# A change to a kernel

A Trainium2 kernel in raw Bass. Each change is traced through the code before it is run; then its result is given, and at the end why.

## The inputs

From the reference program:

~~~python
kernel_name = 'mk_gnn_preln_d4_gnn_r8_937a58'
~~~

The reference program's inputs, by name, type and shape:

~~~text
x: float32 [6250, 128]
src: int32 [100000]
dst: int32 [100000]
edge_attr_3: float32 [100000, 3]
edge_attr_50: float32 [100000, 50]
edge_attr_64: float32 [100000, 64]
edge_weight: float32 [100000]
L0_gnn_W_lin: float32 [128, 128]
L0_gnn_b_lin: float32 [128]
L0_gnn_W_att: float32 [256, 4]
L0_gnn_b_att: float32 [4]
L1_gnn_Wdesc: float32 [128, 64]
L1_gnn_Wi: float32 [128, 128]
L1_gnn_bi: float32 [128]
L1_gnn_Wj: float32 [128, 128]
L1_gnn_bj: float32 [128]
L1_gnn_Wri1: float32 [3, 128, 128]
L1_gnn_bri1: float32 [3, 128]
L1_gnn_Wri2: float32 [3, 128, 128]
L1_gnn_bri2: float32 [3, 128]
L1_gnn_Wd: float32 [128, 128]
L1_gnn_bd: float32 [128]
L1_gnn_u: float32 [128]
L1_gnn_Wra1: float32 [2, 128, 128]
L1_gnn_bra1: float32 [2, 128]
L1_gnn_Wra2: float32 [2, 128, 128]
L1_gnn_bra2: float32 [2, 128]
L2_gnn_msg_w: float32 [256, 128]
L2_gnn_msg_b: float32 [128]
L2_gnn_msg_g: float32 [128]
L2_gnn_msg_beta: float32 [128]
L2_gnn_upd_w: float32 [256, 128]
L2_gnn_upd_b: float32 [128]
L2_gnn_upd_g: float32 [128]
L2_gnn_upd_beta: float32 [128]
L2_gnn_gate_w: float32 [128, 1]
L2_gnn_gate_b: float32 [1]
L3_gnn_mlp_w1: float32 [128, 50]
L3_gnn_mlp_b1: float32 [128]
L3_gnn_mlp_w2: float32 [128, 128]
L3_gnn_mlp_b2: float32 [128]
L3_gnn_lin1_w: float32 [128, 128]
L3_gnn_lin2_w: float32 [128, 128]
L3_gnn_lin2_b: float32 [128]
~~~

## The kernel

This version passes the check below. Parts that the changes do not touch are left out, as marked.

~~~python
from contextlib import ExitStack
import concourse.bass as bass
from concourse import mybir
ALU = mybir.AluOpType
ACT = mybir.ActivationFunctionType
F32 = mybir.dt.float32
BF16 = mybir.dt.bfloat16
F16 = mybir.dt.float16
I32 = mybir.dt.int32
AX = mybir.AxisListType.X
P = 128
N = 6250
# ... lines 13 to 16 left out
T = 784
EP = T * P
PAD_KEY = NP - 1
SLOTS = T + NB - 1
G = 4
STEPS = SLOTS // G
TSTEPS = T // G
# ... lines 24 to 37 left out
AW = H + 1
# ... lines 39 to 53 left out
BANK = 512
# ... lines 55 to 61 left out
        self.i, self.half, self.par, self.fourth, self.quad, self.ring = i, half, par, fourth, quad, ring
# ... lines 63 to 71 left out
    def wait(self, back=0):
# ... lines 73 to 77 left out
def run_steps(eng, chain, stages, n, unroll=2):
    lag = max(t[1] for t in stages)
    total = max(t[1] + (t[3] if len(t) > 3 else n) for t in stages)
    first = max(lag + 2, 2)
    while unroll and (n - first) % unroll:
        first += 1
    def one(r, k=None):
        for t in stages:
            c, size = r - t[1], (t[2] if len(t) > 2 else 1)
            if c % size or (k is None and not 0 <= c < (t[3] if len(t) > 3 else n)):
                continue
            steps = []
            for i in range(c, c + size):
                if k is None:
                    steps.append(Step(i, i // 2, i % 2, i // 4, i % 4, i % RING, i // RING))
                else:
                    steps.append(Step(unroll * k + i, (unroll // 2) * k + i // 2, i % 2, (unroll // 4) * k + i // 4,
                                      i % 4, i % RING, (unroll // RING) * k + i // RING))
            t[0](steps if size > 1 else steps[0])
    if not unroll or n < first + 2 * unroll:
        for r in range(total):
            one(r)
        return
    for r in range(first):
        one(r)
    rounds = (n - first) // unroll
    for u in range(unroll):
        before = chain.done
        one(first + u)
        chain.per = chain.per + chain.done - before if u else chain.done - before
    first += unroll
    with eng.Fori(0, rounds - 1) as k:
        chain.loop = k
        start = chain.done
        for u in range(unroll):
            one(first + u, k)
        assert chain.done - start == chain.per
    chain.loop = None
    chain.done = start + chain.per * (rounds - 1)
    for r in range(n, total):
        one(r)
def wait_step(eng, sem, st, back=0):
# ... lines 120 to 123 left out
def wait_tiles(eng, sem, st):
    eng.wait_ge(sem, min(st.i + 1, TSTEPS) if isinstance(st.i, int) else st.i + 1)
# ... lines 126 to 141 left out
def dram(kn, name, shape, dt=F32):
    return kn.nc.dram_tensor(name, shape, dt, kind="Internal").ap()
def phase(kn, name, build, psums=(), sbufs=(), sems=(), pairs=()):
    nc = kn.nc
    with ExitStack() as ctx:
        res, used = {}, []
        for n, shape, dt in psums:
            res[n] = ctx.enter_context(nc.psum_tensor(f"{name}_{n}", shape, dt))
        for n, shape, dt in sbufs:
            res[n] = ctx.enter_context(nc.sbuf_tensor(f"{name}_{n}", shape, dt))
        for n in sems:
            res[n] = nc.alloc_semaphore(f"{name}_{n}")
            used.append(res[n])
        for n in pairs:
            res[n] = [nc.alloc_semaphore(f"{name}_{n}{j}") for j in range(2)]
            used += res[n]
        bodies = build(res)
        own = {n: nc.alloc_semaphore(f"{name}_{n}_own") for n in bodies}
        used += list(own.values())
        with nc.Block() as block:
            for eng_name, body in bodies.items():
                def run(eng, body=body, sem=own[eng_name]):
                    body(eng, Chain(eng, sem))
                {"sync": block.sync, "tensor": block.tensor, "vector": block.vector,
                 "scalar": block.scalar, "gpsimd": block.gpsimd}[eng_name](run)
        nc.clear_and_free_semaphores(used)
        nc.all_engine_barrier()
def setup(kn, ctx):
    nc = kn.nc
    def sb(name, shape, dt=F32):
        return ctx.enter_context(nc.sbuf_tensor(name, shape, dt))
    kn.X = sb("x_nodes", [P, NB, H])
    kn.ident = sb("ident", [P, P])
    kn.identb = sb("identb", [P, P], BF16)
    kn.ones = sb("ones", [P, P])
    kn.iota = sb("iota", [P, P])
    kn.iotab = sb("iotab", [P, P], BF16)
    kn.pcol = sb("pcol", [P, 1])
    kn.zero1 = sb("zero1", [P, 1])
    kn.half1 = sb("half1", [P, 1])
    kn.cap1 = sb("cap1", [P, 1])
    kn.eps1 = sb("eps1", [P, 1])
    kn.hp1 = sb("half_pi", [P, 1])
    kn.softcols = sb("softcols", [P, 2])
    kn.start = sb("start", [P, 2, NB])
    kn.count = sb("count", [P, 2, NB])
    kn.slot_reg = sb("slot_reg", [P, SLOTS], I32)
    kn.kept_reg = sb("kept_reg", [P, SLOTS], I32)
    kn.cols = sb("columns", [P, 4, SLOTS])
    kn.local = kn.cols[:, :, :].rearrange("p (q c) s -> p q c s", c=2)[:, :, 1, :]
    kn.wt = kn.cols[:, 0, :]
    kn.src_of = kn.cols[:, 2, :].bitcast(I32)
    kn.W = sb("k_weights", [P, len(MATS), H])
    kn.V = sb("k_vectors", [P, len(VECS)])
    kn.R = sb("k_rows", [P, len(ROWS), H])
    kn.tab0 = sb("table", [P, NB * TW])
    kn.TB = kn.tab0[:, 0:NB * H].rearrange("p (b h) -> p b h", h=H)
    kn.sjt = sb("sj_parts", [P, 3, HEADS, NB], BF16)
    kn.node_ld = nc.alloc_semaphore("node_ld")
    kn.low_st = nc.alloc_semaphore("low_st")
    kn.first_sent = nc.alloc_semaphore("first_sent")
    kn.cut = sb("k_cut", [P, SLOTS])
    kn.first = kn.cut[:, 0:8 * NB].rearrange("p (b k) -> p b k", k=8)
    kn.first_at = sb("first_at", [P, NB], I32)
def node_buffers(kn, ctx):
    def sb(name, shape, dt=F32):
        return ctx.enter_context(kn.nc.sbuf_tensor(name, shape, dt))
    kn.dst_of = sb("k_dst_of", [P, T], I32)
    kn.both = sb("both", [P, 2 * NB * AW])
    kn.sums0 = kn.both[:, 0:NB * AW]
    kn.Hn = kn.sums0[:, 0:NB * H].rearrange("p (b h) -> p b h", h=H)
    kn.odd = kn.both[:, NB * AW:]
    kn.AC = kn.odd[:, 0:NB * H].rearrange("p (b h) -> p b h", h=H)
    kn.gate = sb("gate", [P, NB])
def flat(kn, t):
    return t[:, :, :].rearrange("p b h -> p (b h)")
def constants(kn):
    def sb(name, shape, dt):
        return kn.keys_ctx.enter_context(kn.nc.sbuf_tensor(name, shape, dt))
    ins = kn.ins
    kn.lo_rows = dram(kn, "lo_rows", (2, EP), F16)
    kn.before = sb("before", [P, P], F32)
    kn.beforeh, kn.penh, kn.identh, kn.onesh, kn.iotah = (
        sb(n, [P, P], F16) for n in ("beforeh", "penh", "identh", "onesh", "iotah"))
    kn.twiceh = sb("twiceh", [P, P], F16)
    kn.tile_counts = sb("tile_counts", [P, GT * NB], F32)
    kn.tile_base = sb("tile_base", [P, 2, GT * NB], F16)
    kn.kin = sb("kin", [P, 2, T], I32)
    kn.klh = sb("klh", [P, 2, T], F16)
    kn.khh = sb("khh", [P, 2, T], F16)
    kn.klf = sb("klf", [P, T], F32)
    kn.linb = sb("linb", [P, 2, T], F16)
    def build(r):
# ... lines 235 to 240 left out
        def vector(e, ch):
# ... lines 242 to 253 left out
            ch(e.tensor_copy(kn.identb[:, :], kn.ident[:, :]))
# ... lines 255 to 270 left out
        def sync(e, ch):
# ... lines 272 to 278 left out
            for n, t in ((kn.W, ins["mats"]), (kn.V, ins["vecs"])):
                e.dma_start(n[tuple([slice(None)] * len(t.shape))], t).then_inc(kn.node_ld, 16)
            e.dma_start(kn.R[:, :, :].rearrange("p r h -> p (r h)"),
                        ins["rows"].to_broadcast([P, len(ROWS) * H])).then_inc(kn.node_ld, 16)
# ... lines 283 to 286 left out
    phase(kn, "const", build, sbufs=[("ii", [P, P], I32), ("ip", [P, 1], I32), ("lin", [P, 2, T], I32),
                                     ("a", [P, 2, T], I32), ("b", [P, 2, T], I32), ("c", [P, 2, T], I32)],
          sems=["ready", "pad", "ld", "lo"])
def spread_low(kn, e, out, steps, i):
    return e.tensor_tensor(out, kn.klh[:, 1, None, i * GT:(i + 1) * GT].to_broadcast([P, P, GT]), steps[:, :, :], ALU.is_equal)
def spread_high(kn, e, out, steps, i):
    return e.tensor_tensor(out, kn.khh[:, :, None, i * GT:(i + 1) * GT].to_broadcast([P, 2, NB, GT]),
                           steps[:, None, 0:NB, :].to_broadcast([P, 2, NB, GT]), ALU.is_equal)
def both_hot(kn, e, out, i):
    return e.tensor_tensor(out, kn.khh[:, :, bass.ds(i * GT, GT)].unsqueeze(3).to_broadcast([P, 2, GT, NB]),
                           kn.iotah[:, None, None, 0:NB].to_broadcast([P, 2, GT, NB]), ALU.is_equal)
# ... lines 298 to 304 left out
def front(kn):
# ... lines 306 to 309 left out
    kn.firsts = dram(kn, "firsts", (EP, 8))
    def build(r):
        def vector(e, ch):
            e.memset(r["zero"][:, :], 0.0).then_inc(r["zero_ok"], 1)
            ch(e.tensor_copy(r["steps"][:, :, :], kn.iotah[:, :].unsqueeze(2).to_broadcast([P, P, GT])))
# ... lines 315 to 390 left out
        def tensor(e, ch):
            for i in range(total):
# ... lines 393 to 418 left out
                if i < n:
                    e.wait_ge(r["hot"], i + 1)
                    for j in range(GT):
                        e.matmul(r["hs"][:, 0:NB], r["los"][:, i % 3, :, j], r["hi"][:, i % 3, 1, :, j],
                                 start=(i == 0 and j == 0), stop=(i == n - 1 and j == GT - 1), skip_group_check=True)
                    e.matmul(r["hd"][:, 0:GT * NB], r["to_row"][:, P - i:2 * P - i], r["hi"][:, i % 3, 0, :, :].rearrange("p b t -> p (b t)"),
                             start=(i == 0), stop=(i == n - 1), skip_group_check=True).then_inc(r["pe"], 1)
# ... lines 426 to 449 left out
    phase(kn, "front", build, psums=[(m, [P, BANK], F32) for m in ("hs", "hd", "pA", "pB")],
# ... lines 451 to 457 left out
def offsets(kn):
    half = SLOTS // 2
    nt = -(-T // P)
    def build(r):
        def tensor(e, ch):
            e.matmul(r["small"][:, 0:NB], kn.before[:, :], kn.count[:, 1, :], start=True, stop=True)
            e.matmul(r["small"][:, NB:2 * NB], kn.ones[:, :], kn.count[:, 1, :], start=True, stop=True,
                     skip_group_check=True)
            e.wait_ge(r["grouped"], 1)
            e.matmul(r["small"][:, 2 * NB:3 * NB], kn.before[:, :], r["group"][:, :], start=True, stop=True,
                     skip_group_check=True)
            e.matmul(r["small"][:, 3 * NB:4 * NB], kn.ones[:, :], r["group"][:, :], start=True, stop=True,
                     skip_group_check=True).then_inc(r["sums"], 1)
# ... lines 471 to 546 left out
    phase(kn, "offsets", build, psums=[("small", [P, 512], F32), ("tiles", [P, 2, 2, 512], F32)],
# ... lines 548 to 553 left out
def sort(kn):
# ... lines 555 to 557 left out
    kn.by_src_rec = dram(kn, "src_records", (EP, P))
    def bank(st, u):
        return ((1, 2, 0, 2) if st.par else (0, 1, 2, 0))[u]
    def build(r):
        def sync(e, ch):
            def load_rows(st):
                wait_step(e, r["turned"], st, 2)
                for q in range(2):
                    e.dma_start(r["rows"][:, st.par, q, :],
                                kn.lo_rows[q:q + 1, bass.ds(st.i * (GT * P), GT * P)].to_broadcast([P, GT * P])
# ... lines 568 to 574 left out
            run_steps(e, ch, [(load_rows, 0), (load_records, 1)], n, 0)
        def vector(e, ch):
            e.memset(r["rec"][:, :, :, :], 0.0).then_inc(r["cleared"], 1)
            e.tensor_copy(r["upto"][:, 3, GT - 1, :], kn.start[:, 1, :]).then_inc(r["bumped"], 1)
            def bump(st):
# ... lines 580 to 582 left out
                e.tensor_tensor(r["upto"][:, st.quad, :, :],
                                r["prefix"][:, 0:GT * NB].rearrange("p (t b) -> p t b", b=NB),
                                r["upto"][:, (st.quad + 3) % 4, GT - 1:GT, :].to_broadcast([P, GT, NB]), ALU.add
# ... lines 586 to 594 left out
            def score(st, u):
                e.wait_ge(r["looked"], st.i * 4 + (u + 1))
                e.tensor_tensor(r["prod"][:, 2 * u:2 * u + 2, :, :],
                                r["sj"][:, bank(st, u), 0:2 * wide].rearrange("p (t k b) -> p t k b", t=2, k=HEADS),
                                r["ohhi"][:, st.quad, 0, 2 * u:2 * u + 2, :].unsqueeze(2).to_broadcast([P, 2, HEADS, NB]),
                                ALU.mult).then_inc(r["scored"], 1)
            def place(st):
                wait_step(e, r["ranked"], st)
                wait_step(e, r["placed"], st, 1)
                e.tensor_tensor(r["pick"][:, 1, :, :], r["rank"][:, 0:GT * NB].rearrange("p (t b) -> p t b", b=NB),
# ... lines 605 to 607 left out
                e.tensor_tensor(r["pick"][:, 0, :, :], r["drank"][:, 0:GT * NB].rearrange("p (t b) -> p t b", b=NB),
# ... lines 609 to 612 left out
                ch(e.tensor_reduce(r["pos"][:, st.par, :], r["pick"][:, 1, :, :], AX, ALU.add))
                wait_quad(e, r, "rec_ld", st, 1)
                wait_step(e, r["dtaken"], st)
                ch(e.tensor_reduce(r["rec"][:, st.quad, :, W_POS], r["pick"][:, 0, :, :], AX, ALU.add))
# ... lines 617 to 626 left out
            run_steps(e, ch, [(bump, 2), (place, 3), (hot, 0), (finish, 3)], n, 0)
        def scalar(e, ch):
# ... lines 629 to 650 left out
            run_steps(e, ch, [(wide_hot, 1), (low, 0), (keys, 2), (mask, 1)], n, 0)
            ch.wait()
        def tensor(e, ch):
            def prefix(st):
# ... lines 655 to 658 left out
                for j in range(GT):
                    ins = e.matmul(r["prefix"][:, j * NB:GT * NB].rearrange("p (t b) -> p t b", b=NB),
                                   r["ohlo"][:, st.par, j, :],
                                   r["ohhi"][:, st.quad, 1, j:j + 1, :].to_broadcast([P, GT - j, NB]),
                                   start=(j == 0), stop=(j == GT - 1), skip_group_check=True)
                ins.then_inc(r["prefixed"], 1)
            def same(st):
                wait_step(e, r["turned"], st)
                wait_step(e, r["masked"], st, 1)
                for h in range(2):
                    e.matmul(r["same"][:, h, :, :], kn.identh[:, :], kn.penh[:, None, :].to_broadcast([P, 4, P]),
                             start=True, stop=False, skip_group_check=True)
                    for j in range(4):
                        t = r["ohTs"][:, st.quad, (4 * h + j) * P:(4 * h + j + 1) * P]
                        ins = e.matmul(r["same"][:, h, j, :], t, t, start=False, stop=(j == 3), skip_group_check=True)
                ins.then_inc(r["same_done"], 1)
            def rank(st):
# ... lines 676 to 679 left out
                for j in range(GT):
                    out, at = r["rank"][:, j * NB:(j + 1) * NB], slice(j * P, (j + 1) * P)
                    upto = r["upto"][:, st.quad, j - 1, :] if j else r["upto"][:, (st.quad + 3) % 4, GT - 1, :]
                    e.matmul(out, r["ohTf"][:, st.par, at], upto, start=True, stop=False, skip_group_check=True)
                    ins = e.matmul(out, r["mask"][:, st.par, j, :], r["ohhi"][:, st.quad, 1, j, :],
                                   start=False, stop=True, skip_group_check=True)
                ins.then_inc(r["ranked"], 1)
            def drank(st):
# ... lines 688 to 690 left out
                e.matmul(out, kn.beforeh[:, :], r["ohhi"][:, st.quad, 0, :, :].rearrange("p t b -> p (t b)"),
                         start=True, stop=False, skip_group_check=True)
                for k, t in enumerate((kn.twiceh, kn.identh)):
                    ins = e.matmul(out, t[:, bass.ds(st.i, 1)].to_broadcast([P, P]), kn.tile_base[:, k, :],
                                   start=False, stop=(k == 1), skip_group_check=True)
                ins.then_inc(r["dranked"], 1)
            def look(st, u):
# ... lines 698 to 700 left out
                for i in range(2):
                    t = r["ohTd"][:, st.quad, (2 * u + i) * P:(2 * u + i + 1) * P]
                    for part in range(3):
                        ins = e.matmul(r["sj"][:, bank(st, u), i * wide:(i + 1) * wide], t,
                                       kn.sjt[:, part, :, :].rearrange("p k b -> p (k b)"), start=(part == 0),
                                       stop=(part == 2), skip_group_check=True)
# ... lines 707 to 713 left out
            run_steps(e, ch, [(prefix, 1), (same, 1), (late, 3), (rank, 2), (drank, 2), (early, 2)], n, 0)
        def gpsimd(e, ch):
# ... lines 716 to 724 left out
            run_steps(e, ch, [(send, 0)], n, 0)
# ... lines 726 to 729 left out
    phase(kn, "sort", build, psums=[("same", [P, 2, 4, P], F32), ("prefix", [P, BANK], F32),
                                    ("rank", [P, BANK], F32), ("drank", [P, BANK], F32),
                                    ("sj", [P, 3, BANK], F32)],
               sbufs=[("rows", [P, 2, 2, GT * P], F16), ("rec", [P, 4, GT, P], F32), ("ohlo", [P, 2, GT, P], F16),
                      ("ohhi", [P, 4, 2, GT, NB], F16), ("ohTs", [P, 4, GT * P], F16), ("ohTd", [P, 4, GT * P], BF16),
                      ("ohTf", [P, 2, GT * P], F32), ("dist", [P, GT, P], F16), ("mask", [P, 2, GT, P], F16), ("pick", [P, 2, GT, NB], F32),
# ... lines 736 to 740 left out
def mat(kn, name, rows=P):
# ... lines 742 to 749 left out
def slot_values(kn, e, regs, st, which, first=0):
    e.load(regs, kn.slot_reg[which:which + 1, bass.ds(st.i * G + first * G, G)])
    return [e.snap(g, min_val=0, max_val=(T if which % 64 == 0 else NB) - 1) for g in regs]
def add_stages(kn, e, ch, r, q, lag, into):
# ... lines 754 to 770 left out
    return [(stage(j), lag, 1, STEPS) for j in range(G)]
def hot_stages(kn, e, ch, r, q, lag, back, ring, scale=None):
# ... lines 773 to 787 left out
    return [(stage(j), lag, 1, STEPS) for j in range(G)]
# ... lines 789 to 791 left out
def l0_segments(kn):
    kn.run_ml = dram(kn, "run_ml", (EP, 2 * HEADS))
# ... lines 794 to 800 left out
    both = hl.rearrange("p (c k) -> p c k", k=2 * HEADS)
    piece = T // PIECES
    def build(r):
# ... lines 804 to 822 left out
        def vector(e, ch):
# ... lines 824 to 842 left out
            ch(e.tensor_scalar(r["through"][:, :], r["any"][:, :].to_broadcast([P, HEADS]), -1.0, 1.0, ALU.mult, ALU.add))
# ... lines 844 to 865 left out
            ch(e.tensor_scalar(r["ends"][:, 0:HEADS], r["any"][:, :].to_broadcast([P, HEADS]), NEG, None, ALU.mult))
# ... lines 867 to 905 left out
    phase(kn, "l0g", build, psums=[(n, [P, BANK], F32) for n in ("pa", "pb", "pc")],
# ... lines 907 to 912 left out
def l0_messages(kn):
    kn.by_dst = dram(kn, "dst_rows", (EP + SPARE * P, DROW))
# ... lines 915 to 920 left out
    def build(r):
        def sync(e, ch):
# ... lines 923 to 926 left out
            ready = [(c + 1) * part // G for c in range(7)] + [STEPS]
# ... lines 928 to 930 left out
        def vector(e, ch):
# ... lines 932 to 981 left out
            def msg_b(st):
# ... lines 983 to 985 left out
                ch(e.tensor_tensor(r["out"][:, st.quad, :, 0:H].rearrange("p j (k c) -> p j k c", k=HEADS),
                                   r["hs"][:, st.quad, :, 0:H].rearrange("p j (k c) -> p j k c", k=HEADS),
                                   a.unsqueeze(3).to_broadcast([P, G, HEADS, H // HEADS]), ALU.mult))
# ... lines 989 to 1006 left out
            run_steps(e, ch, [(alpha_a, 6), (msg_a, 7), (local_a, 1), (alpha_b, 6), (msg_b, 7), (alpha_c, 6),
                              (local_b, 1), (msg_c, 7), (table, 3)], STEPS, 0)
            e.wait_ge(r["msg_ok"], STEPS)
# ... lines 1010 to 1014 left out
        def tensor(e, ch):
            def turn(st):
                wait_step(e, r["hot"], st)
                wait_step(e, r["ohT_ok"], st, 2)
                for j in range(G):
                    ins = e.transpose(r["pT"][:, st.par, j, :], r["oh"][:, st.quad, j, :], kn.identb[:, :])
                ins.then_inc(r["turned"], 1)
            def pick(st):
                blocks = slot_values(kn, e, kn.slot_regs["tensor"], st, 96)
                if isinstance(st.i, int) and st.i == 0:
                    e.wait_ge(r["table_ok"], 1)
                wait_step(e, r["ohT_ok"], st)
                wait_step(e, r["rows_ok"], st, 2)
                for j in range(G):
# ... lines 1029 to 1035 stand in the diff
                e.activation(r["a"][:, st.quad, :, :], r["a"][:, st.quad, :, :], ACT.Exp).then_inc(r["exp_ok"], 1)
            def rows(st):
                wait_step(e, r["picked"], st)
                wait_step(e, r["msg_ok"], st, 4)
                e.activation(r["hs"][:, st.quad, :, :], r["pX"][:, st.par, :, 0:TW], ACT.Copy).then_inc(r["rows_ok"], 1)
            def copy(st):
                wait_step(e, r["turned"], st)
                wait_step(e, r["picked"], st, 4)
                e.activation(r["ohT"][:, st.quad, :, :], r["pT"][:, st.par, 0:G, :], ACT.Copy).then_inc(r["ohT_ok"], 1)
            def meta(st):
                tiles = slot_values(kn, e, kn.slot_regs["scalar"], st, 64)
                wait_step(e, r["loaded"], st)
# ... lines 1048 to 1051 left out
            run_steps(e, ch, [(meta, 0), (exp, 5), (rows, 3), (copy, 1)], STEPS, 0)
        def gpsimd(e, ch):
# ... lines 1054 to 1056 left out
                e.indirect_dma_start(r["ml"][:, b, :], None, kn.run_ml[:, :],
                                     bass.IndirectOffsetOnAxis(ap=r["at"][:, b:b + 1], axis=0), bounds_check=EP - 1
                                     ).then_inc(r["got"], 16)
            def send(st):
                wait_step(e, r["msg_ok"], st)
                take_waits(e, kn.tally)
                for j in range(G):
                    e.indirect_dma_start(kn.by_dst[:, :],
                                         bass.IndirectOffsetOnAxis(ap=r["idx"][:, st.quad, j:j + 1], axis=0),
                                         r["out"][:, st.quad, j, :], None).then_inc(r[f"sent{st.quad}"], 16)
            run_steps(e, ch, [(send, 0)], STEPS, 0)
# ... lines 1068 to 1074 stand in the diff
                      ("f", [P, NB], F32), ("at", [P, NB], I32), ("l", [P, NB, HEADS], F32),
                      ("ml", [P, NB, 2 * HEADS], F32), ("meta", [P, RING, G, META], F32), ("turns", [32, SLOTS], I32)],
               sems=["at_ok", "got", "table_ok", "spare", "hot", "turned", "ohT_ok", "picked", "rows_ok", "a_ok", "exp_ok", "msg_ok",
                     "loaded", "meta_ok"] + [f"ld{c}" for c in range(8)] + [f"sent{j}" for j in range(4)])
def l0_sums(kn):
    by_tile = kn.by_dst[0:EP, :].rearrange("(t p) c -> p t c", p=P)
    def sums(r, st, j):
        return r["pR"][:, st.quad, j // 2, (j % 2) * 256:(j % 2) * 256 + AW]
    def kept(kn, e, name, st):
        regs = kn.slot_regs[name]
        e.load(regs, kn.kept_reg[0:1, bass.ds(st.i * G, G)])
# ... lines 1086 to 1088 left out
    def build(r):
        def sync(e, ch):
# ... lines 1091 to 1095 left out
            run_steps(e, ch, [(load, 0)], TSTEPS, 0)
        def gpsimd(e, ch):
            def take(st):
                at = kept(kn, e, "gpsimd", st)
                if not isinstance(st.i, int) or st.i < TSTEPS:
# ... lines 1101 to 1107 left out
            run_steps(e, ch, [(take, 1, 1, STEPS)], TSTEPS, 0)
            e.wait_ge(r["taken"], STEPS)
            ch(e.tensor_copy(kn.src_of, kn.cols[:, 2, :]))
            ch.wait()
        def vector(e, ch):
# ... lines 1113 to 1121 left out
            def accumulate(e, st, j):
                acc = (kn.odd if j % 2 else kn.sums0)[:, bass.ds(blocks[j] * AW, AW)]
                return e.tensor_tensor(acc, acc, sums(r, st, j), ALU.add)
            def add(st):
# ... lines 1126 to 1133 left out
                if not (isinstance(st.i, int) and st.i == STEPS - 1):
# ... lines 1135 to 1142 left out
            run_steps(e, ch, [(add, 5, 1, STEPS), (hot, 2, 1, STEPS), (add_rest, 5, 1, STEPS)], TSTEPS, 0)
            ch.wait()
            e.wait_ge(r["added"], STEPS)
        def scalar(e, ch):
# ... lines 1147 to 1155 left out
            run_steps(e, ch, [(hot, 2, 1, STEPS)], TSTEPS, 0)
            ch.wait()
        def tensor(e, ch):
# ... lines 1159 to 1167 left out
            run_steps(e, ch, [(add, 3, 1, STEPS)], TSTEPS, 0)
        return dict(sync=sync, gpsimd=gpsimd, vector=vector, scalar=scalar, tensor=tensor)
    phase(kn, "l0m", build, psums=[("pR", [P, 4, 2, BANK], F32)],
               sbufs=[("rows", [P, KEPT0 * G * DROW], F32), ("oh", [P, 3, G, P], F32)],
               sems=["taken", "hot", "hot_rest", "summed", "added"] + [f"ld{j}" for j in range(RING)])
def gather_rows(kn, e, r, table, width, columns, used, ring=4, steps=STEPS):
# ... lines 1174 to 1188 left out
def soft_layers(kn, name, layers, columns=()):
# ... lines 1190 to 1196 left out
    def build(r):
# ... lines 1198 to 1208 left out
        def tensor(e, ch):
            e.wait_ge(r["made"], 1)
            for i in products:
# ... lines 1212 to 1220 left out
                if lay.w == "turn":
# ... lines 1222 to 1230 left out
        def vector(e, ch):
# ... lines 1232 to 1238 left out
            for i in range(n + 2):
                lay, c = layers[min(i, n - 1) // NW], i % NW
                if i < n and lay.into is not None:
                    e.wait_ge(r["product"], upto(products, i))
                    state = wide(kn, lay.into, c)
                    if lay.w == "turn":
# ... lines 1245 to 1284 left out
                    ch.until(done[i - 1])
                    e.activation(part(i - 1), part(i - 1), ACT.Ln, bias=kn.half1[:, 0:1], scale=0.5
                                 ).then_inc(r["logged"], 1)
                if i < len(softs):
                    if lay.into is not None:
                        ch.until(clamped)
                        ch(e.activation(part(i), part(i), ACT.Exp, bias=kn.cap1[:, 0:1], scale=-1.0))
                    else:
                        e.wait_ge(r["clamped"], upto(clamps, i))
                        ch(e.activation(part(i), part(i), ACT.Exp))
                    done[i] = ch.done
        return dict(tensor=tensor, vector=vector, scalar=scalar)
# ... lines 1297 to 1302 stand in the diff
        wait_step(e, used, st, 4)
        e.dma_start(r["rec"][:, st.quad, :, 0:width], rows[:, bass.ds(st.i * G, G), column:column + width]
                    ).then_inc(r[f"ld{st.quad}"], 16)
    return load
def kept_tile(r, at):
    return r["prod"][:, bass.ds(at * P, P)]
def kept_step(r, st):
    return r["prod"][:, bass.ds((st.i % KEEP) * (G * P), G * P)]
def kept_values(kn, e, st):
    regs = kn.slot_regs["tensor"]
    e.load(regs, kn.kept_reg[64:65, bass.ds(st.i * G, G)])
    return [e.snap(g, min_val=0, max_val=KEEP * G - 1) for g in regs]
def l1_edges(kn):
    def build(r):
# ... lines 1317 to 1324 left out
        def sync(e, ch):
            run_steps(e, ch, [(load_records(kn, e, r, C64, A64, r["rec_turned"]), 0)], TSTEPS, 0)
        def gpsimd(e, ch):
            gather_rows(kn, e, r, kn.l1_rows, H, kn.dst_of, r["prod_ok"], RING, TSTEPS)
        def tensor(e, ch):
            def turn_rec(st):
# ... lines 1331 to 1333 left out
                for u in range(2):
                    ins = e.transpose(r["pD"][:, st.par, u * P:(u + 1) * P],
                                      r["rec"][:, st.quad, 2 * u:2 * u + 2, :].rearrange("p q c -> p (q c)"), kn.ident[:, :])
                ins.then_inc(r["rec_turned"], 1)
            def mults(st):
# ... lines 1339 to 1343 left out
                        at = slice(q * A64, (q + 1) * A64)
                        ins = e.matmul(r["pG"][:, st.par, q, u * P:(u + 1) * P], r["dT"][at, st.par, u, :], w[at, :],
                                       start=True, stop=True)
                        if u:
                            ins.then_inc(r["g_done"], 1)
            def add(st):
                kept = kept_values(kn, e, st)
                wait_step(e, r["hot"], st)
                wait_tiles(e, r["prod_ok"], st)
                wait_step(e, r["added"], st, 2)
                for j in range(G):
# ... lines 1355 to 1361 stand in the diff
                if not isinstance(st.i, int) or st.i > 1:
                    e.wait_ge(r["g_done"], st.i * 2 - 2)
                e.activation(r["dT"][:, st.par, :, :].rearrange("p u c -> p (u c)"), r["pD"][:, st.par, 0:2 * P], ACT.Copy
                             ).then_inc(r["dT_ok"], 1)
            run_steps(e, ch, [(copy_rec, 0)], TSTEPS, 0)
        def vector(e, ch):
            def prod(st):
                e.wait_ge(r["g_done"], st.i * 2 + 2)
                e.wait_ge(r[f"got{st.ring}"], st.eighth * (16 * G) + 16 * G)
                wait_step(e, r["summed"], st, 4)
                e.tensor_tensor(kept_step(r, st).rearrange("p (u q c) -> p q u c", u=2, q=2),
# ... lines 1373 to 1377 left out
            run_steps(e, ch, in_turn(add_stages(kn, e, ch, r, 1, 6, kn.MT), hot_stages(kn, e, ch, r, 1, 4, 2, 2))
                      + [(prod, 4)], TSTEPS, 0)
            e.wait_ge(r["added"], STEPS)
        return dict(sync=sync, tensor=tensor, scalar=scalar, vector=vector, gpsimd=gpsimd)
    phase(kn, "l1e", build, psums=[("pD", [P, 2, BANK], F32), ("pG", [P, 2, 2, BANK], F32),
# ... lines 1383 to 1386 left out
def l1_layers(kn):
    ln2 = [(f"bri1_{k}", 1.0, -LN2) for k in range(3)] + [(f"bra1_{k}", 1.0, -LN2) for k in range(2)]
    shifted = [("bd", 1.0, -LN2), ("bd", -1.0, CAP), ("bd", 1.0, "bra2_0")]
    lay = [Layer(kn.MT, w="turn", src=kn.MT, into=kn.AC, y=kn.AC)]
    for k in range(3):
        lay.append(Layer(kn.TB, w=f"Wri1_{k}", src=kn.MT, bias=f"bri1_{k}", less=k))
        lay.append(Layer(kn.MT, w=f"Wri2_{k}", src=kn.TB, into=kn.AC, plus=f"bri2_{k}", y=kn.AC))
    lay.append(Layer(kn.TB, w="Wd", src=kn.MT, into=kn.Hn, scale="u", y=kn.Hn, less=5, cap=6))
    lay.append(Layer(kn.MT, w="Wra1_0", src=kn.TB, bias="bra1_0", less=3))
    lay.append(Layer(kn.TB, w="Wra2_0", src=kn.MT, into=kn.Hn, plus=7, y=kn.Hn))
    lay.append(Layer(kn.MT, w="Wra1_1", src=kn.TB, bias="bra1_1", less=4))
# ... lines 1398 to 1447 left out
def l1_nodes(kn):
    kn.dst_local = dram(kn, "dst_local", (SLOTS * P,), BF16)
    kn.l1_rows = dram(kn, "l1_rows", (NP, H))
    even = kn.sums0[:, :].rearrange("p (b w) -> p b w", w=AW)
    odd = kn.odd[:, :].rearrange("p (b w) -> p b w", w=AW)
    own = kn.tab0[:, :].rearrange("p (b w) -> p b w", w=TW)
    left = SLOTS - 6 * P
    def build(r):
# ... lines 1456 to 1461 left out
        def pick(name, k):
            return r[name][:, k % 2, :]
        def parted(name, k):
            return pick(name, k).rearrange("p (h c) -> p h c", h=2)
        def blocks(name, k):
            return pick(name, k).rearrange("p (j c) -> p j c", c=P)
        def gpsimd(e, ch):
            e.wait_ge(r["none_ok"], 1)
            for k in range(GROUPS):
                t, acc, o = group(own[:, :, 0:H], k), group(even[:, :, 0:H], k), group(odd[:, :, 0:H], k)
                ch(e.tensor_tensor(t, t, r["none"][:, GROUPS * k:GROUPS * (k + 1)].unsqueeze(2).to_broadcast([P, GROUPS, H]),
# ... lines 1473 to 1483 left out
        def tensor(e, ch):
# ... lines 1485 to 1489 left out
            def product_i(k):
# ... lines 1491 to 1493 left out
                for h in range(2):
                    ins = e.matmul(r["pI"][:, k % 2, h, 0:SEC], mat(kn, "Wi"), pick("s", k)[:, h * SEC:(h + 1) * SEC],
                                   start=True, stop=True)
                ins.then_inc(r["prod_i"], 1)
            def turn(k):
                for q in halves(k):
# ... lines 1500 to 1503 left out
                    for j, b in enumerate(members(q)):
                        ins = e.transpose(four(r["pT"], q)[:, j, :], kn.Hn[:, b, :], kn.ident[:, :])
# ... lines 1506 to 1516 left out
            for i in range(GROUPS + 2):
                if i > 1:
                    product_i(i - 2)
                if i < GROUPS:
                    turn(i)
                if i > 1:
                    product_j(i - 2)
        def vector(e, ch):
            ch(e.tensor_tensor(kn.count[:, 0, :], even[:, :, H], odd[:, :, H], ALU.add))
# ... lines 1526 to 1538 left out
            def add(k):
                e.wait_ge(r["summed"], k + 1)
                x = group(kn.X, k)
                e.tensor_tensor(x, x, group(even[:, :, 0:H], k), ALU.add).then_inc(r["added"], 1)
# ... lines 1543 to 1563 left out
            def add_j(k):
                for q in halves(k):
                    e.wait_ge(r["prod_j"], q + 1)
                    n = len(members(q))
                    e.tensor_tensor(few_blocks(kn.TB, q), four(r["pJ"], q),
                                    row(kn, "bj").unsqueeze(1).to_broadcast([P, n, H]), ALU.add).then_inc(r["added_j"], 1)
# ... lines 1570 to 1598 left out
        def scalar(e, ch):
# ... lines 1600 to 1609 left out
            def copy(k):
                for q in halves(k):
                    e.wait_ge(r["turned"], q + 1)
                    e.activation(few_blocks(kn.Hn, q), four(r["pT"], q), ACT.Copy).then_inc(r["copied"], 1)
            def cap(k):
                if k > 1:
                    e.wait_ge(r["maxed"], k - 1)
                for q in halves(k):
                    m = members(q)
                    e.activation(blocks("part", k)[:, m[0] - GROUPS * k:m[-1] + 1 - GROUPS * k, :], four(r["pT"], q), ACT.Relu,
# ... lines 1620 to 1626 left out
            def both_exp(k):
                for n in ("i", "j"):
                    e.wait_ge(r[f"clamped_{n}"], k + 1)
                    ch(e.activation(pick(f"part_{n}", k), pick(f"part_{n}", k), ACT.Exp))
            def both_log(k):
                for back, n in ((1, "i"), (0, "j")):
                    ch.wait(back)
                    e.activation(pick(f"part_{n}", k), pick(f"part_{n}", k), ACT.Ln, bias=kn.half1[:, 0:1], scale=0.5
                                 ).then_inc(r[f"logged_{n}"], 1)
            for i in range(GROUPS + 3):
# ... lines 1637 to 1641 left out
                if 0 < i <= GROUPS:
                    e.wait_ge(r["capped1"], 2 * i)
                    ch(e.activation(pick("part", i - 1), pick("part", i - 1), ACT.Exp, bias=kn.cap1[:, 0:1], scale=-1.0))
# ... lines 1645 to 1647 left out
                if 0 < i <= GROUPS:
                    ch.until(exped)
                    e.activation(pick("part", i - 1), pick("part", i - 1), ACT.Ln, bias=kn.half1[:, 0:1], scale=0.5
# ... lines 1651 to 1666 left out
    phase(kn, "l1n", build, psums=[("pT", [P, 2, BANK], F32), ("pI", [P, 2, 2, BANK], F32), ("pJ", [P, 2, BANK], F32)],
# ... lines 1668 to 1673 left out
def l2_nodes(kn):
    kn.l2_rows = dram(kn, "l2_rows", (NP, H))
    w = MATS.index("msg_top")
    w3 = kn.W[:, w:w + 3, :].rearrange("p m h -> p (m h)")
    def build(r):
        def tensor(e, ch):
# ... lines 1680 to 1685 left out
            def turn_out(q):
# ... lines 1687 to 1689 left out
                for j, b in enumerate(members(q)):
                    ins = e.transpose(four(r["pT"], q)[:, j, :], kn.Hn[:, b, :], kn.ident[:, :])
# ... lines 1692 to 1709 left out
        def vector(e, ch):
            e.memset(kn.AC[:, :, :], 0.0).then_inc(r["cleared"], 1)
            for k in range(GROUPS + 1):
# ... lines 1713 to 1718 left out
                if k:
                    x, h = group(kn.X, k - 1), group(kn.Hn, k - 1)
                    e.wait_ge(r["normed0"], 2 * k)
                    ch(e.tensor_tensor(r["gz"][:, :, :], h, row(kn, "gate_w").unsqueeze(1).to_broadcast([P, GROUPS, H]),
# ... lines 1723 to 1742 left out
        def scalar(e, ch):
            for k in range(GROUPS + 1):
                if k < GROUPS:
                    group_root(kn, e, r, k, 0)
                if k:
                    for q in halves(k - 1):
# ... lines 1749 to 1751 left out
                        e.activation(r["hT"][:, q % 2, 0:len(members(q)), :], four(r["pT"], q), ACT.Copy
# ... lines 1753 to 1771 left out
    phase(kn, "l2t", build, psums=[("pA", [P, 2, BANK], F32), ("pT", [P, 2, BANK], F32), ("pC", [P, 4, BANK], F32)],
# ... lines 1773 to 1775 left out
def l2_finish(kn):
    kn.l3_rows = dram(kn, "l3_rows", (NP, H))
    def over(name):
        return row(kn, name).unsqueeze(1).to_broadcast([P, GROUPS, H])
    def build(r):
        def tensor(e, ch):
            for k in range(GROUPS + 3):
# ... lines 1783 to 1797 left out
                if k > 2:
                    for q in halves(k - 3):
# ... lines 1800 to 1802 left out
                        for j, b in enumerate(members(q)):
                            ins = e.transpose(four(r["pT"], q)[:, j, :], kn.Hn[:, b, :], kn.ident[:, :])
# ... lines 1805 to 1813 left out
        def vector(e, ch):
# ... lines 1815 to 1823 left out
            for k in range(GROUPS + 2):
# ... lines 1825 to 1835 left out
                if 0 < k <= GROUPS:
                    t, x, h = group(kn.TB, k - 1), group(kn.X, k - 1), group(kn.Hn, k - 1)
                    g = r["g"][:, GROUPS * (k - 1):GROUPS * k].unsqueeze(2).to_broadcast([P, GROUPS, H])
# ... lines 1839 to 1849 left out
        def scalar(e, ch):
            for k in range(GROUPS + 3):
# ... lines 1852 to 1866 left out
                if k > 2:
                    for q in halves(k - 3):
# ... lines 1869 to 1871 left out
                        e.activation(r["hT"][:, q % 2, 0:len(members(q)), :], four(r["pT"], q), ACT.Copy
# ... lines 1873 to 1883 left out
    phase(kn, "l3t", build, psums=[(n, [P, 2, BANK], F32) for n in ("pA", "pC", "pT", "pB")],
# ... lines 1885 to 1888 left out
def l2_edges(kn):
    def build(r):
# ... lines 1891 to 1894 left out
        def sync(e, ch):
            def load(st):
                wait_step(e, r["turned"], st, 4)
                e.dma_start(r["lrow"][:, st.quad, :],
                            kn.dst_local[None, bass.ds(st.i * (G * P), G * P)].to_broadcast([P, G * P])
                            ).then_inc(r[f"ld{st.quad}"], 16)
            run_steps(e, ch, [(load, 0)], STEPS, 0)
        def gpsimd(e, ch):
            gather_rows(kn, e, r, kn.l2_rows, H, kn.src_of, r["v_ok"])
        def tensor(e, ch):
            def v(st):
# ... lines 1906 to 1908 left out
                e.matmul(r["pV"][:, st.quad, :, :].rearrange("p j c -> p (j c)"), kn.ident[:, :],
                         r["rows"][:, st.quad, :, :].rearrange("p j c -> p (j c)"), start=True, stop=False,
                         skip_group_check=True)
                wait_step(e, r["turned"], st)
                for j in range(G):
                    ins = e.matmul(r["pV"][:, st.quad, j, :], r["ohT"][:, st.par, j, :], block(kn, kn.TB, blocks[j]),
                                   start=False, stop=(j == G - 1), skip_group_check=True)
# ... lines 1916 to 1924 left out
            run_steps(e, ch, [(add, 6), (v, 2)], STEPS, 0)
        def scalar(e, ch):
# ... lines 1927 to 1938 left out
            run_steps(e, ch, [(relu, 5), (square, 3)], STEPS, 0)
        def vector(e, ch):
# ... lines 1941 to 1959 left out
            def shifted(st):
# ... lines 1961 to 1963 left out
                e.tensor_tensor(r["z"][:, st.quad, :, :], r["pV"][:, st.quad, :, :], row(kn, "msg_beta").unsqueeze(1).to_broadcast([P, G, H]), ALU.add
                                ).then_inc(r["affine"], 1)
            run_steps(e, ch, [(std, 4)] + in_turn(add_stages(kn, e, ch, r, 0, 7, kn.AC),
                                                  hot_stages(kn, e, ch, r, 0, 4, 4, 4, kn.wt))
                      + [(scaled, 4), (turned, 1), (shifted, 4)], STEPS, 0)
            e.wait_ge(r["added"], STEPS)
        return dict(sync=sync, gpsimd=gpsimd, tensor=tensor, scalar=scalar, vector=vector)
    phase(kn, "l2e", build, psums=[("pV", [P, 4, G, P], F32), ("pR", [P, 2, G, P], F32)],
# ... lines 1972 to 1975 left out
def l3_edges(kn):
    wide = 64
    def build(r):
# ... lines 1979 to 1986 left out
        r["soft"] = piece(2 * BANK).rearrange("p (k c) -> p k c", k=2)
        r["s"] = piece(2 * BANK).rearrange("p (k c) -> p k c", k=2)
        def sync(e, ch):
            e.wait_ge(r["cleared"], 1)
            run_steps(e, ch, [(load_records(kn, e, r, 0, A50, r["rec_turned"]), 0)], TSTEPS, 0)
        def gpsimd(e, ch):
            gather_rows(kn, e, r, kn.l3_rows, H, kn.dst_of, r["prod_ok"], RING, TSTEPS)
        def tensor(e, ch):
            def turn_rec(st):
# ... lines 1996 to 1998 left out
                for u in range(2):
                    ins = e.transpose(r["pD"][:, st.par, u * P:(u + 1) * P],
# ... lines 2001 to 2007 left out
            def even(st):
                wait_step(e, r["dT_ok"], st)
                wait_step(e, r["s_ok"], st, 2)
                hidden(st, 0).then_inc(r["even"], 1)
            def odd(st):
                wait_step(e, r["even"], st)
                hidden(st, 1).then_inc(r["h_done"], 1)
            def filt(st):
                wait_step(e, r["s_ok"], st)
                wait_step(e, r["prod_ok"], st, 2)
                for j in range(G):
                    at = (j % 2) * 2 + j // 2
                    ins = e.matmul(r["pW"][:, st.par, j, :], r["s"][:, st.par, at * P:(at + 1) * P], mat(kn, "mlp_w2"),
                                   start=True, stop=True)
                ins.then_inc(r["w_done"], 1)
            def add(st):
                kept = kept_values(kn, e, st)
                wait_step(e, r["hot"], st)
                wait_tiles(e, r["prod_ok"], st)
                wait_step(e, r["added"], st, 2)
                for j in range(G):
# ... lines 2029 to 2035 stand in the diff
                wait_step(e, r["rec_turned"], st)
                wait_step(e, r["h_done"], st, 2)
                e.activation(r["dT"][:, st.par, :, :].rearrange("p u c -> p (u c)"), r["pD"][:, st.par, 0:2 * P], ACT.Copy).then_inc(r["dT_ok"], 1)
            def soft(st):
                wait_step(e, r["h_done"], st)
                wait_step(e, r["s_ok"], st, 2)
                t = r["soft"][:, st.par, :]
                ch(e.activation(t, r["pH"][:, st.par, :], ACT.Relu, bias=kn.softcols[:, 0:1], scale=-1.0))
                ch.wait()
                ch(e.activation(t, t, ACT.Exp, bias=kn.cap1[:, 0:1], scale=-1.0))
                ch.wait()
                e.activation(t, t, ACT.Ln, bias=kn.half1[:, 0:1], scale=0.5).then_inc(r["log_ok"], 1)
            run_steps(e, ch, [(soft, 3), (copy_rec, 1)], TSTEPS, 0)
        def vector(e, ch):
# ... lines 2050 to 2054 left out
            def biased(st):
                wait_step(e, r["w_done"], st)
                e.tensor_tensor(r["pW"][:, st.par, :, :], r["pW"][:, st.par, :, :],
                                row(kn, "mlp_b2").unsqueeze(1).to_broadcast([P, G, H]), ALU.add).then_inc(r["w_ok"], 1)
# ... lines 2059 to 2067 left out
            run_steps(e, ch, [(ssp, 4), (biased, 6)]
                      + in_turn(add_stages(kn, e, ch, r, 1, 8, kn.AC), hot_stages(kn, e, ch, r, 1, 6, 2, 2, kn.cut))
                      + [(prod, 6)], TSTEPS, 0)
            e.wait_ge(r["added"], STEPS)
        return dict(sync=sync, tensor=tensor, scalar=scalar, vector=vector, gpsimd=gpsimd)
    phase(kn, "l3e", build, psums=[("pD", [P, 2, BANK], F32), ("pH", [P, 2, BANK], F32), ("pW", [P, 2, G, P], F32),
                                    ("pR", [P, 2, G, P], F32)],
               sbufs=[("prod", [P, KEEP * G * P], F32)],
               sems=["cleared", "hot", "even", "rec_turned", "dT_ok", "h_done", "log_ok", "s_ok",
                     "w_done", "w_ok", "prod_ok", "summed", "added"]
               + [f"ld{j}" for j in range(4)] + [f"got{j}" for j in range(RING)])
def l3_finish(kn):
    whole = N // P
    def build(r):
        def tensor(e, ch):
            def turn(k):
# ... lines 2084 to 2098 left out
            turn(0)
            for k in range(GROUPS):
                if k + 1 < GROUPS:
                    turn(k + 1)
                product(k)
        def vector(e, ch):
# ... lines 2105 to 2107 left out
            def bias(k):
                for q in halves(k):
                    e.wait_ge(r["product"], q + 1)
                    n = len(members(q))
                    e.tensor_tensor(few_blocks(kn.MT, q), r["p"][:, q % 4, 0:n * P].rearrange("p (j c) -> p j c", c=P),
                                    row(kn, "lin2_b").unsqueeze(1).to_broadcast([P, n, H]), ALU.add).then_inc(r["biased"], 1)
# ... lines 2114 to 2163 left out
    phase(kn, "l3c", build, psums=[("p", [P, 4, BANK], F32), ("pA", [P, 2, BANK], F32)],
          sbufs=[("part", [P, 2, GROUPS, P], F32), ("T", [P, 4, 4, P], F32)],
          sems=["product", "copied", "biased", "clamped", "logged", "maxed", "turned", "added", "kept", "st"])
def layout(inp):
# ... lines 2168 to 2188 left out
    for k, n in (("ri1", 3), ("ri2", 3), ("ra1", 2), ("ra2", 2)):
        for i in range(n):
            m[f"W{k}_{i}"] = f["L1_gnn_W" + k][i].T
            v[f"b{k}_{i}"] = f["L1_gnn_b" + k][i]
# ... lines 2193 to 2195 left out
    for i, n in enumerate(MATS):
        a["mats"][:m[n].shape[0], i, :m[n].shape[1]] = m[n]
        if n in ("mlp_w1", "Wdesc"):
            a["mats"][64:64 + m[n].shape[0], i, :] = m[n]
# ... lines 2200 to 2209 left out
def build_program(nc, ins, out):
    kn = Buffers()
    kn.nc, kn.ins, kn.out = nc, ins, out
    kn.tally = nc.alloc_semaphore("tally")
    kn.slot_regs = {n: [e.alloc_register(f"slot{j}") for j in range(G)]
                    for n, e in (("vector", nc.vector), ("tensor", nc.tensor), ("scalar", nc.scalar), ("sync", nc.sync),
                                ("gpsimd", nc.gpsimd))}
    kn.add_regs = [[nc.vector.alloc_register(f"add{h}_{j}") for j in range(G)] for h in range(2)]
# ... lines 2218 to 2232 left out
        kn.MT = ctx.enter_context(nc.sbuf_tensor("spare", [P, NB, H], F32))
# ... lines 2234 to 2241 left out
def kernel(**inputs):
# ... lines 2243 to 2248 left out
    args = {n: nc.dram_tensor(n, arrays[n].shape, _mybir.dt.from_np(arrays[n].dtype), kind="ExternalInput").ap()
# ... lines 2250 to 2254 left out
~~~

## The check

Each version is built for the chip and then run in the instruction-level simulator with its race detector on. The run must end, and the outputs must be finite and agree with the reference within bounds. A version can fail by a data race, a semaphore race, a deadlock, NaN or inf, wrong values, a read of memory that it has not written, or a refusal by the build. The simulator fills memory that was never written with NaN and refuses most reads of bytes that still belong to an earlier tile. The race detector takes semaphore waits and drains, with what follows from them, as order. Queue order serves between TensorE's matmuls and transposes, except in the row-tile case below; on another engine it does not order a compute instruction's write after an earlier compute instruction's read, whatever the distance. It also counts as data races, when nothing orders them, two engines on one PSUM bank and 32-partition quadrant, reads included; two matmuls from different row tiles of one tiling mode into one bank and quadrant; and two Pool instructions in which different Q7 cores both read or both write the same 16 partitions, the cores being counted from each operand's start partition. A wait on an engine's compute instruction covers its earlier compute instructions. Most reads of SBUF or PSUM bytes last written under another tensor's name are refused, padding included.

## Change 1, to the kernel above

~~~diff
--- before.py
+++ after.py
@@ -1029,7 +1029,9 @@
                     ins = e.matmul(r["pX"][:, st.par, j, 0:TW], r["ohT"][:, st.quad, j, :],
                                    kn.tab0[:, bass.ds(blocks[j] * TW, TW)], start=True, stop=True)
                 ins.then_inc(r["picked"], 1)
-            run_steps(e, ch, [(pick, 3), (turn, 1)], STEPS, 0)
+            def extra(st):
+                keep_busy(kn, e, r["pZ"][:, :], 3)
+            run_steps(e, ch, [(pick, 3), (extra, 3), (turn, 1), (extra, 1)], STEPS, 0)
         def scalar(e, ch):
             def exp(st):
                 wait_step(e, r["a_ok"], st)
@@ -1068,7 +1070,7 @@
             for j in range(4):
                 e.wait_ge(r[f"sent{j}"], 16 * G * (STEPS // 4))
         return dict(sync=sync, vector=vector, tensor=tensor, scalar=scalar, gpsimd=gpsimd)
-    phase(kn, "l0d", build, psums=[("pT", [P, 2, 2 * G, P], BF16), ("pX", [P, 2, G, 2 * P], F32)],
+    phase(kn, "l0d", build, psums=[("pT", [P, 2, 2 * G, P], BF16), ("pX", [P, 2, G, 2 * P], F32), ("pZ", [P, BANK], F32)],
                sbufs=[("oh", [P, 4, G, P], BF16), ("ohT", [P, 4, G, P], F32),
                       ("out", [P, 4, G, DROW], F32), ("hs", [P, 4, G, TW], F32), ("a", [P, 4, G, HEADS], F32), ("t", [P, 4, G], F32),
                       ("idx", [P, 4, G], I32), ("dump", [P, SPARE], F32), ("ispare", [P, SPARE], I32),
@@ -1297,6 +1299,10 @@
     phase(kn, name, build, psums=[("p", [P, 4, 2, BANK], F32)],
           sbufs=[("part", [P, 4, 2, SEC], F32), ("cols", [P, max(1, len(columns))], F32)],
           sems=["made", "product", "updated", "clamped", "logged", "maxed"])
+def keep_busy(kn, e, out, n):
+    for _ in range(n):
+        e.matmul(out.rearrange("p (j c) -> p j c", c=P), kn.identb[:, :],
+                 kn.identb[:, None, :].to_broadcast([P, out.shape[-1] // P, P]), start=True, stop=True, skip_group_check=True)
 def load_records(kn, e, r, column, width, used):
     rows = kn.by_src_rec.rearrange("(t p) c -> p t c", p=P)
     def load(st):
@@ -1355,7 +1361,9 @@
                     ins = e.matmul(r["pR"][:, st.par, j, :], r["oh"][:, st.par, j, :], kept_tile(r, kept[j]),
                                    start=True, stop=True)
                 ins.then_inc(r["summed"], 1)
-            run_steps(e, ch, [(mults, 1), (add, 3, 1, STEPS), (turn_rec, 0)], TSTEPS, 0)
+            def extra(st):
+                keep_busy(kn, e, r["pD"][:, 1 - st.par, 2 * P:4 * P], 4)
+            run_steps(e, ch, [(mults, 1), (extra, 1), (add, 3, 1, STEPS), (turn_rec, 0), (extra, 0)], TSTEPS, 0)
         def scalar(e, ch):
             def copy_rec(st):
                 wait_step(e, r["rec_turned"], st)
@@ -2029,7 +2037,9 @@
                     ins = e.matmul(r["pR"][:, st.par, j, :], r["oh"][:, st.par, j, :], kept_tile(r, kept[j]),
                                    start=True, stop=True)
                 ins.then_inc(r["summed"], 1)
-            run_steps(e, ch, [(add, 7, 1, STEPS), (filt, 5), (even, 2), (turn_rec, 0), (odd, 2)], TSTEPS, 0)
+            def extra(st):
+                keep_busy(kn, e, r["pD"][:, 1 - st.par, 2 * P:4 * P], 3)
+            run_steps(e, ch, [(add, 7, 1, STEPS), (filt, 5), (even, 2), (turn_rec, 0), (odd, 2), (extra, 2)], TSTEPS, 0)
         def scalar(e, ch):
             e.preload_act_table_set("natural_log_exp_and_others")
             def copy_rec(st):
~~~

### Trace

1. The diff, hunk by hunk.
- Hunk 1 (`l0_messages`, tensor): adds stage `extra`, three matmuls into `pZ`, at lags 3 and 1. No semaphore.
- Hunk 2 (`l0d` phase): adds PSUM tensor `pZ`, [128, 512] fp32.
- Hunk 3: new `keep_busy`: n matmuls, stationary `identb`, moving `identb` broadcast, `start=True, stop=True`, no wait, no increment.
- Hunk 4 (`l1_edges`, tensor): `extra`, four matmuls into `pD[:, 1 - st.par, 256:512]`, at lags 1 and 0.
- Hunk 5 (`l3_edges`, tensor): `extra`, three matmuls into `pD[:, 1 - st.par, 256:512]`, at lag 2, last in the round.

2. PSUM space in `l0d`. `pT` is 2·8·128·2 = 4096 bytes, 2 banks. `pX` is 2·4·256·4 = 8192 bytes, 4 banks. `pZ` is 2048 bytes, 1 bank. The total is 14336 of 16384 bytes, 7 of 8 banks, and every size is a whole number of banks. It fits.

3. Operands of `keep_busy`. For `pZ` the output is [128, 4, 128] fp32, 512 columns, one bank; the moving operand is [128, 4, 128] bf16 with a step of 0 in the middle. For `pD` the output is [128, 2, 128]. Both inputs are bf16 in SBUF, the output is fp32 in PSUM, and the partition dimension steps normally. `identb` is written under that name by `e.tensor_copy(kn.identb[:, :], kn.ident[:, :])` in the `const` phase, which ends in `nc.all_engine_barrier()`. All `run_steps` calls pass unroll 0, so `st.par` is a Python integer and `1 - st.par` is static. The operands are legal and written.

4. `pZ`. Only TensorE touches it, with full 128-row matmuls that queue order serves. No other engine names its bank and nothing reads it. Hunks 1 and 2 are clean.

5. Banks of `pD`. The shape is [128, 2, 512] fp32, so `pD[:, par, :]` is exactly one 2 KiB bank. Columns 256:512, written by `extra`, share the bank with columns 0:256, which ScalarE reads in `copy_rec`: `e.activation(r["dT"]..., r["pD"][:, st.par, 0:2 * P], ACT.Copy)`. Both cover all four quadrants. The Trainium skill, page "PSUM — Partial Sum Buffer", states that two engines on one bank and quadrant collide even at disjoint columns. So each `extra` must be ordered against every `copy_rec` of the same bank.

6. `l1e`, TensorE order. Round r issues `mults(r-1)`, `extra(r-1)`, `add(r-3)`, `turn_rec(r)`, `extra(r)`.
- Round 0: `turn_rec(0)` into bank 0, `extra(0)` into bank 1.
- Round 1: `mults(0)`, `extra(0)` into bank 1, `turn_rec(1)` into bank 1, `extra(1)` into bank 0.
- Round 100: `mults(99)`, `extra(99)` into bank 0, `turn_rec(100)` into bank 0, `extra(100)` into bank 1.
- Round 196 (TSTEPS = 784/4 = 196): `mults(195)`, `extra(195)` into bank 0.

7. Does `extra(r)` at lag 0 meet `copy_rec(r-1)`, the reader of bank 1 - r%2? It follows `mults(r-1)`, which reads `dT[.., st.par, ..]` as written by `copy_rec(r-1)`. The waits of `mults` (lines 1339 to 1343) are left out; the passing code needs `dT_ok` ≥ r there, but that line is not printed, so nothing is concluded from it. The later reader `copy_rec(r+1)` waits on `rec_turned` ≥ r+2, raised by a transpose issued after this `extra`. The lag-1 `extra(r-1)` uses bank r%2: its earlier reader is `copy_rec(r-2)`, its later reader `copy_rec(r)` waits on `turn_rec(r)`, issued after it. The design is consistent in `l1e`, subject to the unprinted wait.

8. `l3e`, TensorE order. Round r issues `add(r-7)`, `filt(r-5)`, `even(r-2)`, `turn_rec(r)`, `odd(r-2)`, `extra(r-2)`. `extra(r-2)` writes bank 1 - (r-2)%2 = (r-1)%2.
- Round 0: `turn_rec(0)`, bank 0, `rec_turned` 1.
- Round 1: `turn_rec(1)`, bank 1, `rec_turned` 2.
- Round 2: `even(0)`, `turn_rec(2)` bank 0, `odd(0)`, `extra(0)` into bank 1.
- Round 100: `extra(98)` into bank 1, last turned by `turn_rec(99)`.
- Round 196: `extra(194)` into bank 1, turned by `turn_rec(195)`. Round 197: `extra(195)` into bank 0.

9. Which ScalarE read holds bank (r-1)%2 at round r? It is `copy_rec(r-1)`. Its waits are `wait_step(e, r["rec_turned"], st)` and `wait_step(e, r["h_done"], st, 2)`. For step 1 that is `rec_turned` ≥ 2, met in round 1, and no earlier `h_done`. For step r-1 it is `rec_turned` ≥ r and `h_done` ≥ r-2, raised by `odd(r-3)` in round r-1. Both are met before round r begins, so `copy_rec(r-1)` is not ordered after `extra(r-2)`.

10. Is it ordered before? That needs TensorE to have seen, by the end of round r, `dT_ok` ≥ r or the increment of a later ScalarE compute instruction, directly or through a chain of waits.
- `even(r-2)` waits `dT_ok` ≥ r-1, which covers `copy_rec(r-2)`, the other bank.
- `even(r-2)` also waits `s_ok` for step r-4; `filt(r-5)` waits `s_ok` for step r-5. ScalarE runs `soft(q-3)` then `copy_rec(q-1)` in round q, so `soft(r-4)`, behind `s_ok` of r-4, is in round r-1 and covers only `copy_rec(r-3)`.
- `odd(r-2)` waits on TensorE's own `even`.
- `add(r-7)` waits on `prod_ok` and `hot` for older steps.
- The waits of `turn_rec` and the body of `hidden` (lines 1996 to 1998, 2001 to 2007) are left out. `turn_rec(r)` overwrites bank r%2, whose last reader is `copy_rec(r-2)`; the overwrite itself requires nothing of `copy_rec(r-1)`.
- VectorE offers no path in round 2: no `s_ok`, `prod_ok` or `added` wait is active there, since `filt` and `add` have not started and `even(0)` has no earlier `s_ok` to wait for.

In round 2 the only printed cross-engine wait is `dT_ok` ≥ 1. `extra(0)` writes bank 1, columns 256:512, while `copy_rec(1)` reads bank 1, columns 0:256, and no printed semaphore chain joins them in either direction. The pair recurs in every round from 2 to 196. The index `1 - st.par` is right for a lag of 0 behind a wait on the previous copy; at lag 2, after `even` has waited only for step r-2, it selects the busy bank.

11. Remaining effects. `start=True` clears the written-bits of the `pD` bank but not its data, and `pD` holds only transposes into columns 0:256, so the values read are unchanged. Nothing reads columns 256:512. In `l1e`, `mults` uses 64-row tiles into `pG`, a different bank from `pD`, so the row-tile rule is not touched by `extra`. No wait or increment is added or removed, so semaphore counts hold and no cycle of waits arises.

12. Weighing. The build should accept the operands and the 7 banks of `l0d`. `l0d` should run clean and `l1e` probably does, resting on the unprinted wait in `mults`. In `l3e` the TensorE write of `extra(0)` and the ScalarE read of `copy_rec(1)` share bank 1 of `pD` on all quadrants with no order on any printed line; the detector goes by order, so timing does not hide it. The forecast is a PSUM bank conflict reported as a data race, first at round 2 of `l3e`.

Verdict before the run: it fails with a data race (chance of passing: 6 in 100).

### Result

The version failed with a data race.

~~~text
PsumBankConflict: PSUM bank conflict (core 0): PE WRITE(l3e_pD) and the earlier Activation READ(l3e_pD) both use PSUM bank 1, partitions 0-31, and nothing orders them: the earlier instruction is Activation instruction #5614 and engine PE is only synchronized with Activation instructions through #5613.
Prior Instruction I-150598 : ACT Activation wait:S[l3e_rec_turned]>=2 out=[dt.float32@table_set+2304:[[6909, 128], [1, 256]]] in=[dt.float32@l3e_pD_set+512:[[1024, 128], [1, 256]], 0, 1, 0] func=ActivationFunctionType.Copy  update:S[l3e_dT_ok]++1
Current Instruction I-138573 :  PE Matmult out=[dt.float32@l3e_pD_set+768:[[1024, 128], [1, 256]]] in=[dt.bfloat16@identb_set:[[128, 128], [0, 2], [1, 128]], dt.bfloat16@identb_set:[[128, 128], [1, 128]]] start_tensor_calc=True stop_tensor_calc=True tile_size=(128, 128) tile_position=(0, 0) 
~~~

## Trying a fix

Steps 8 to 10 found this fault. The PE Matmult into `l3e_pD_set+768` is `extra(0)` on bank 1; Activation #5614, waiting `l3e_rec_turned`>=2, is `copy_rec(1)`. PE's order through #5613 covers only `copy_rec(0)`. `extra` needs the freed bank `st.par`, ahead of `turn_rec`, whose increment releases that bank's next reader.

~~~diff
--- before.py
+++ after.py
@@ -2039,6 +2039,6 @@
                 ins.then_inc(r["summed"], 1)
             def extra(st):
-                keep_busy(kn, e, r["pD"][:, 1 - st.par, 2 * P:4 * P], 3)
-            run_steps(e, ch, [(add, 7, 1, STEPS), (filt, 5), (even, 2), (turn_rec, 0), (odd, 2), (extra, 2)], TSTEPS, 0)
+                keep_busy(kn, e, r["pD"][:, st.par, 2 * P:4 * P], 3)
+            run_steps(e, ch, [(add, 7, 1, STEPS), (filt, 5), (even, 2), (extra, 2), (turn_rec, 0), (odd, 2)], TSTEPS, 0)
         def scalar(e, ch):
             e.preload_act_table_set("natural_log_exp_and_others")
~~~

In round r, `even(r-2)` waits `dT_ok` >= r-1, so `copy_rec(r-2)` has left bank r%2 before `extra(r-2)` writes it. The next reader, `copy_rec(r)`, waits on `turn_rec(r)`, now issued after `extra`. Changing only the index would leave that later reader unordered. Counts and PSUM space stay the same. The remaining risk is a hidden fault elsewhere, such as the unprinted wait in `mults` of `l1e`, though the run reported nothing there. A pass is expected. Chance of passing: 94 in 100.

The patched version passed the check.

The pass confirms the reordered `extra` in `l3_edges`, and the unchanged `extra` stages of `l0d` and `l1e` ran in the same version; no run tested a hunk alone. It does not confirm a chip run, since the patched version was not run on a chip. The patch cures the fault: it adds no wait, keeps all the filler matmuls, and changes only their place in the round and the bank that each stage writes.

## Why change 1 failed

The rule is in the message and in the Trainium skill, "PSUM — Partial Sum Buffer": two engines on one bank and quadrant collide even at disjoint columns. The original kernel had no such write. Its transposes came before their copies through `rec_turned`, and after the bank's previous copy through the `dT_ok` wait in `even`.

A chip is harmed when the accesses overlap (not run): that page gives status 1004 and mostly wrong data for the colliding read.

The trace in hindsight. Steps 9 and 10 decided it and hold. Step 7 rested on the left-out waits of `mults`, step 10 on the left-out waits of `turn_rec` and the body of `hidden`. The message settles step 10 for the reported pair: no unprinted wait covered `copy_rec(1)`. The patched version keeps the `l0d` and `l1e` stages, which settles steps 2 to 4 and 7 for the checker. Step 10's recurrence in rounds 3 to 196 agrees with the printed waits, still rests on those left-out lines, and was not reported by the run. The trace named no second fault, and the runs showed none.

To carry over. When a filler matmul writes unused columns of a PSUM bank and 32-partition quadrant that another engine reads or writes, work out the bank for each round from the stage's lag and parity index. Then check that a wait, or a chain of waits, puts it after the other engine's previous access to that bank and quadrant. Check also that the next such access, if there is one, waits, directly or through a chain, on an increment made by the filler or by a later matmul, transpose or explicit drain on TensorE.
